# A change to a kernel

A Trainium2 kernel in Tile for eight cores. Each change is traced through the code before it is run; then its result is given, and at the end why.

## The inputs

From the reference program:

~~~python
kernel_name = 'mk_recurrent_d1_jaxref_r8_4fe92c'
~~~

The reference program's inputs, by name, type and shape, before any split over the cores:

~~~text
L0_attn_x: bfloat16 [8, 512, 128]
L0_attn_uv_w: bfloat16 [128, 256]
L0_attn_o_w: bfloat16 [128, 128]
L0_attn_rpe_pos_w: bfloat16 [1, 32]
L0_attn_rpe_ln_w: bfloat16 [3, 32]
L0_attn_rpe_ln_b: bfloat16 [3, 32]
L0_attn_rpe_fc_w: bfloat16 [3, 32, 32]
L0_attn_rpe_out_ln_w: bfloat16 [32]
L0_attn_rpe_out_ln_b: bfloat16 [32]
L0_attn_rpe_out_w: bfloat16 [32, 128]
L0_ffn_W1: bfloat16 [8, 128, 512]
L0_ffn_b1: bfloat16 [8, 512]
L0_ffn_W2: bfloat16 [8, 512, 128]
L0_ffn_b2: bfloat16 [8, 128]
L0_ffn_Wr: bfloat16 [128, 8]
L0_ffn_br: bfloat16 [8]
L0_ffn_gamma: bfloat16 [128]
L0_ffn_beta: bfloat16 [128]
~~~

## The kernel

This version passes the check below.

~~~python
import ml_dtypes
import numpy as np
import concourse.bass as bass
from concourse import mybir
from concourse.libnrt import PhysicalAddress
from concourse.replica_groups import get_dma_mask_from_physical, logical_to_physical_core_id
F32 = mybir.dt.float32
BF = mybir.dt.bfloat16
U32 = mybir.dt.uint32
AF = mybir.ActivationFunctionType
ALU = mybir.AluOpType
AX = mybir.AxisListType
ET = mybir.EngineType
EPS = 1e-5
def input_shard_spec():
    return {"L0_attn_x": (("core_a", "core_b", "hbm"), None, None)}
def _tables():
    idx = (4 * np.arange(128)[None, :] + np.arange(4)[:, None]).reshape(-1)
    k = idx.astype(np.float64) + 0.5
    def cs(rows):
        ang = 2 * np.pi * np.outer(rows, k) / 1024.0
        t = np.stack([np.cos(ang), np.sin(ang)], 1)
        t = t.reshape(4, 128, 2, 512).transpose(1, 0, 2, 3)
        return np.ascontiguousarray(t).astype(ml_dtypes.bfloat16)
    half = cs(idx + 0.5)
    whole = cs(idx.astype(np.float64))
    whole = np.ascontiguousarray(whole.reshape(128, 4, 2, 2, 256).transpose(3, 0, 1, 2, 4))
    q = np.arange(128)
    pack = np.zeros((128, 64 + 24 + 8), np.float32)
    pack[:, :64] = np.eye(128).astype(ml_dtypes.bfloat16).view(np.float32)
    for r in range(8):
        p = 4 * q + r // 2
        pos = p if r % 2 == 0 else -(p + 1)
        pack[:, 64 + 3 * r] = pos
        pack[:, 65 + 3 * r] = pos.astype(np.float64) ** 2
        pack[:, 66 + 3 * r] = np.where(np.abs(pos) < 512, 0.99 ** np.abs(pos) / 1024.0, 0.0)
    pack[:, 88:96] = np.arange(8)[None, :]
    return half, whole, pack
def kernel(tc, ins, outs):
    nc = tc.nc
    out = outs[0]
    half_np, whole_np, pack_np = _tables()
    half_d = nc.inline_tensor(half_np, name="dft_half")
    whole_d = nc.inline_tensor(whole_np, name="dft_whole")
    pack_d = nc.inline_tensor(pack_np, name="const_pack")
    x = ins["L0_attn_x"]
    V, A, G, T, S = nc.vector, nc.scalar, nc.gpsimd, nc.tensor, nc.sync
    class Chain:
        def mm(self, *a, **k):
            return T.matmul(*a, **k)
    with (
        tc.sbuf_pool(name="sb", bufs=1) as sb,
        tc.psum_pool(name="ps", bufs=1) as ps,
        tc.manual_schedule(engines={ET.PE, ET.Activation, ET.DVE, ET.Pool, ET.SP}),
    ):
        def st_(shape, dt, name):
            return sb.tile(shape, dt, name=name)
        def pt(shape, dt, name, tag):
            return ps.tile(shape, dt, name=name, tag=tag)
        xt = st_([128, 4, 128], BF, "xt")
        S.dma_start(out=xt[:], in_=x[0].rearrange("(p c) d -> p c d", p=128))
        pack = st_([128, 96], F32, "pack")
        S.dma_start(out=pack[:], in_=pack_d[:, :])
        wrow = st_([128, 32], BF, "wrow")
        S.dma_start(out=wrow[:], in_=ins["L0_attn_rpe_pos_w"][:, :].to_broadcast([128, 32]))
        wr = st_([128, 8], BF, "wr")
        S.dma_start(out=wr[:], in_=ins["L0_ffn_Wr"][:, :])
        uvw = st_([128, 256], BF, "uvw")
        S.dma_start(out=uvw[:], in_=ins["L0_attn_uv_w"][:, :])
        whole = [st_([128, 4, 2, 256], BF, f"whole{i}") for i in range(2)]
        half = st_([128, 4, 2, 512], BF, "half")
        for i in range(2):
            S.dma_start(out=whole[i][:], in_=whole_d[i])
        b1all = st_([128, 8, 4], BF, "b1all")
        S.dma_start(out=b1all[:], in_=ins["L0_ffn_b1"][:, :].rearrange("e (p c) -> p e c", c=4))
        S.dma_start(out=half[:, 0:2], in_=half_d[:, 0:2])
        S.dma_start(out=half[:, 2:4], in_=half_d[:, 2:4])
        fcw = st_([32, 3, 32], BF, "fcw")
        A.dma_start(out=fcw[:], in_=ins["L0_attn_rpe_fc_w"][:, :, :].rearrange("l f g -> f l g"))
        roww = st_([32, 128], BF, "roww")
        A.dma_start(out=roww[:], in_=ins["L0_attn_rpe_out_w"][:, :])
        A.preload_act_table(AF.Sqrt)
        zero_row = st_([128, 512], BF, "zero_row")
        G.memset(zero_row[:], 0.0)
        lnp = st_([32, 8], BF, "lnp")
        with nc.allow_non_contiguous_dma(reason="small"):
            G.dma_start(out=lnp[:, 0:3], in_=ins["L0_attn_rpe_ln_w"][:, :].rearrange("l f -> f l"))
            G.dma_start(out=lnp[:, 4:7], in_=ins["L0_attn_rpe_ln_b"][:, :].rearrange("l f -> f l"))
            G.dma_start(out=lnp[:, 3:4], in_=ins["L0_attn_rpe_out_ln_w"][:].rearrange("(f o) -> f o", o=1))
            G.dma_start(out=lnp[:, 7:8], in_=ins["L0_attn_rpe_out_ln_b"][:].rearrange("(f o) -> f o", o=1))
        br = st_([1, 8], BF, "br")
        G.dma_start(out=br[:], in_=ins["L0_ffn_br"][:].rearrange("(o e) -> o e", o=1))
        mhalf = st_([128, 4], F32, "mhalf")
        G.memset(mhalf[:], -0.5)
        eps = st_([128, 1], F32, "eps")
        V.memset(eps[:], EPS)
        ones_bf = st_([128, 128], BF, "ones_bf")
        V.memset(ones_bf[:], 1.0)
        pid = V.partition_id()
        ident = pack[:, 0:64].bitcast(BF)
        iota8 = pack[:, 88:96]
        wu = pt([128, 512], F32, "wu", "b5")
        for _ in range(9):
            T.matmul(wu[:], lhsT=zero_row[:, 0:128], rhs=zero_row[:], start=True, stop=True)
        st = st_([128, 4, 6], F32, "st")
        mv = st_([128, 4, 2], F32, "mv")
        for c in range(4):
            V.bn_stats(st[:, c], xt[:, c])
        for c in range(4):
            V.bn_aggr(mv[:, c], st[:, c])
        sd = st_([128, 4], F32, "sd")
        A.activation(sd[:], mv[:, :, 1], AF.Sqrt, bias=eps[:, 0:1])
        A.preload_act_table(AF.Silu)
        tab = st_([128, 3], F32, "tab")
        V.tensor_copy(tab[:], pack[:, bass.ds(pid * 3 + 64, 3)])
        wst = st_([128, 6], F32, "wst")
        wmv = st_([128, 2], F32, "wmv")
        V.bn_stats(wst[:], wrow[:])
        V.bn_aggr(wmv[:], wst[:])
        rr = [st_([128, 1], F32, f"rr{i}") for i in range(4)]
        ve = [st_([128, 1], F32, f"ve{i}") for i in range(4)]
        V.tensor_scalar(ve[0][:], tab[:, 1:2], wmv[:, 1:2], EPS, ALU.mult, ALU.add)
        G.tensor_tensor(rr[0][:], ve[0][:], mhalf[:, 0:1], ALU.pow)
        rn = st_([128, 2, 4], F32, "rn")
        V.reciprocal(rn[:, 0], sd[:])
        V.scalar_tensor_tensor(rn[:, 1], mv[:, :, 0], -1.0, rn[:, 0], ALU.mult, ALU.mult)
        hl = st_([128, 2, 8], BF, "hl")
        rn_f = rn[:].rearrange("p a c -> p (a c)")
        V.tensor_copy(hl[:, 0], rn_f)
        V.tensor_sub(hl[:, 1], rn_f, hl[:, 0])
        m_ps = pt([128, 1], F32, "m_ps", "b7")
        ch = Chain()
        k = 0
        for z in range(2):
            for c in range(4):
                ch.mm(m_ps[:], lhsT=xt[:, c], rhs=hl[:, z, c : c + 1], start=(k == 0), stop=False)
                ch.mm(m_ps[:], lhsT=ones_bf[:], rhs=hl[:, z, 4 + c : 5 + c], start=False, stop=(k == 7))
                k += 1
        xn = st_([128, 4, 128], BF, "xn")
        wrf = st_([128, 8], F32, "wrf")
        V.tensor_scalar(wrf[:], wr[:], 1.0 / 512.0, None, ALU.mult)
        V.tensor_scalar(xn[:, 0], xt[:, 0], rn[:, 0, 0:1], rn[:, 1, 0:1], ALU.mult, ALU.add)
        wc = st_([128, 32], F32, "wc")
        hn = [st_([128, 32], BF, f"hn{i}") for i in range(4)]
        V.tensor_scalar(wc[:], wrow[:], wmv[:, 0:1], tab[:, 0:1], ALU.subtract, ALU.mult)
        V.tensor_scalar(hn[0][:], wc[:], rr[0][:, 0:1], None, ALU.mult)
        mb = st_([128, 1], F32, "mb")
        V.tensor_copy(mb[:], m_ps[:])
        lg_ps = pt([128, 8], F32, "lg_ps", "b7")
        cl = Chain()
        cl.mm(lg_ps[:], lhsT=mb[:].to_broadcast([128, 128]), rhs=wrf[:], start=True, stop=False)
        cl.mm(lg_ps[:], lhsT=ones_bf[0:1, :], rhs=br[:], start=False, stop=True)
        xnT_ps = pt([128, 4, 128], BF, "xnT_ps", "b1")
        T.transpose(xnT_ps[:, 0], xn[:, 0], ident)
        hT = [pt([32, 128], BF, f"hT{i}", "b0") for i in range(1)]
        T.transpose(hT[0][:], hn[0][:], ident)
        for c in range(1, 4):
            V.tensor_scalar(xn[:, c], xt[:, c], rn[:, 0, c : c + 1], rn[:, 1, c : c + 1], ALU.mult, ALU.add)
            T.transpose(xnT_ps[:, c], xn[:, c], ident)
        lnf = st_([32, 8], F32, "lnf")
        V.tensor_copy(lnf[:], lnp[:])
        lnh = st_([32, 8], F32, "lnh")
        a = [st_([32, 128], BF, f"a{i}") for i in range(4)]
        A.activation(a[0][:], hT[0][:], AF.Silu, scale=lnf[:, 0:1], bias=lnf[:, 4:5])
        lg = st_([128, 8], F32, "lg")
        V.tensor_copy(lg[:], lg_ps[:])
        ls = st_([128, 8], F32, "ls")
        V.max(ls[:], lg[:])
        ix = st_([128, 8], U32, "ix")
        V.max_index(ix[:], ls[:], lg[:])
        xnT = st_([128, 4, 128], BF, "xnT")
        xnT_f = xnT[:].rearrange("d c t -> d (c t)")
        V.tensor_copy(xnT[:], xnT_ps[:])
        w1 = [st_([128, 512], BF, f"w1_{k}") for k in range(2)]
        w2 = [st_([128, 4, 128], BF, f"w2_{k}") for k in range(2)]
        b2 = [st_([1, 128], BF, f"b2_{k}") for k in range(2)]
        ev = []
        for k in range(2):
            e = S.value_load(ix[0:1, k : k + 1], min_val=0, max_val=7)
            ev.append(e)
            S.dma_start(out=w1[k][:], in_=ins["L0_ffn_W1"][bass.ds(e, 1), :, :].rearrange("e d f -> (e d) f"))
        for k in range(2):
            S.dma_start(out=w2[k][:], in_=ins["L0_ffn_W2"][bass.ds(ev[k], 1), :, :].rearrange("e (p c) d -> (e p) c d", p=128))
        for k in range(2):
            S.dma_start(out=b2[k][:], in_=ins["L0_ffn_b2"][bass.ds(ev[k], 1), :])
        ow = st_([128, 128], BF, "ow")
        S.dma_start(out=ow[:], in_=ins["L0_attn_o_w"][:, :])
        gam = st_([128, 128], BF, "gam")
        bet = st_([128, 128], BF, "bet")
        S.dma_start(out=gam[:], in_=ins["L0_ffn_gamma"][:].rearrange("(o e) -> o e", o=1).to_broadcast([128, 128]))
        S.dma_start(out=bet[:], in_=ins["L0_ffn_beta"][:].rearrange("(o e) -> o e", o=1).to_broadcast([128, 128]))
        fs = st_([32, 3], F32, "fs")
        V.reduce_sum(fs[:], fcw[:], axis=AX.X)
        fn = st_([32, 3], F32, "fn")
        V.tensor_scalar(fn[:], fs[:], -1.0 / 32.0, None, ALU.mult)
        fcc = st_([32, 3, 32], BF, "fcc")
        V.tensor_scalar(fcc[:, 0], fcw[:, 0], fn[:, 0:1], None, ALU.add)
        h_cur = pt([128, 32], F32, "h1", "b0")
        T.matmul(h_cur[:], lhsT=a[0][:], rhs=fcc[:, 0], start=True, stop=True)
        v_ps = pt([128, 4, 128], F32, "v_ps", "b1")
        for c in range(4):
            T.matmul(v_ps[:, c], lhsT=xnT[:, c], rhs=uvw[:, 128:256], start=True, stop=True)
        u_ps = pt([128, 512], F32, "u_ps", "b2")
        T.matmul(u_ps[:], lhsT=uvw[:, 0:128], rhs=xnT_f, start=True, stop=True)
        v = st_([128, 4, 128], BF, "v")
        uT = st_([128, 512], BF, "uT")
        A.activation(v[:], v_ps[:], AF.Silu)
        scr = st_([128, 32], F32, "scr")
        def rpe_norm(i, h):
            hb = st_([128, 32], F32, f"hb{i}")
            V.tensor_copy(hb[:], h[:])
            V.tensor_tensor_reduce(scr[:], h[:], hb[:], 1.0 / 32.0, EPS, ALU.mult, ALU.add, ve[i][:])
            G.tensor_tensor(rr[i][:], ve[i][:], mhalf[:, 0:1], ALU.pow)
            V.tensor_scalar(hn[i][:], hb[:], rr[i][:, 0:1], None, ALU.mult)
            t = pt([32, 128], BF, f"hT{i}", "b0")
            T.transpose(t[:], hn[i][:], ident)
            return t
        def rpe_silu(i, t):
            A.activation(a[i][:], t[:], AF.Silu, scale=lnf[:, i : i + 1], bias=lnf[:, 4 + i : 5 + i])
        def rpe_tanh(i, t):
            th = st_([32, 128], F32, f"rth{i}")
            z = st_([32, 128], F32, f"rz{i}")
            A.activation(th[:], t[:], AF.Tanh, scale=lnh[:, i : i + 1], bias=lnh[:, 4 + i : 5 + i])
            V.tensor_scalar(z[:], t[:], lnf[:, i : i + 1], lnf[:, 4 + i : 5 + i], ALU.mult, ALU.add)
            V.scalar_tensor_tensor(a[i][:], th[:], 1.0, z[:], ALU.add, ALU.mult)
        vp = [pt([128, 2, 2, 128], F32, f"vp{i}", f"b{3 + i}") for i in range(2)]
        vh = [st_([128, 2, 2, 128], BF, f"vh{i}") for i in range(2)]
        vs = [st_([128, 2, 2, 128], BF, f"vs{i}") for i in range(2)]
        def fwd(p, tabf, srcf, i, t, kc):
            cz = Chain()
            for c in range(4):
                cz.mm(p[:, t, kc], lhsT=tabf(c, t, 2 * i + kc), rhs=srcf(t, c), start=(c == 0), stop=(c == 3))
        def vfwd(i, t, kc):
            fwd(vp[i], lambda c, t, kk: whole[i][:, c, t, kc * 128 : kc * 128 + 128], lambda t, c: v[:, c], i, t, kc)
        t1 = rpe_norm(1, h_cur)
        A.activation(uT[:], u_ps[:], AF.Silu)
        rpe_silu(1, t1)
        V.tensor_scalar(fcc[:, 1], fcw[:, 1], fn[:, 1:2], None, ALU.add)
        V.tensor_scalar(fcc[:, 2], fcw[:, 2], fn[:, 2:3], 0.5, ALU.add, ALU.mult)
        V.tensor_scalar(lnh[:], lnf[:], 0.5, None, ALU.mult)
        vfwd(0, 0, 0)
        vfwd(0, 1, 0)
        h_cur = pt([128, 32], F32, "h2", "b0")
        T.matmul(h_cur[:], lhsT=a[1][:], rhs=fcc[:, 1], start=True, stop=True)
        A.preload_act_table(AF.Gelu)
        vfwd(0, 0, 1)
        vfwd(0, 1, 1)
        nmax = st_([128, 1], F32, "nmax")
        V.tensor_scalar(nmax[:], ls[:, 0:1], -0.5, None, ALU.mult)
        rt = st_([128, 8], F32, "rt")
        A.activation(rt[:], ls[:], AF.Tanh, scale=0.5, bias=nmax[:, 0:1])
        ixf = st_([128, 2], F32, "ixf")
        V.tensor_copy(ixf[:], ix[:, 0:2])
        t2 = rpe_norm(2, h_cur)
        oh = st_([128, 2, 8], F32, "oh")
        V.tensor_tensor(oh[:], ixf[:].unsqueeze(2).to_broadcast([128, 2, 8]), iota8.unsqueeze(1).to_broadcast([128, 2, 8]), ALU.is_equal)
        b1m = st_([128, 2, 4, 8], F32, "b1m")
        b1s = st_([128, 2, 4], F32, "b1s")
        b1v = b1all[:].rearrange("p e c -> p c e")
        for k in range(2):
            V.tensor_tensor(b1m[:, k], b1v, oh[:, k].unsqueeze(1).to_broadcast([128, 4, 8]), ALU.mult)
        V.reduce_sum(b1s[:], b1m[:], axis=AX.X)
        rpe_tanh(2, t2)
        vfwd(1, 0, 0)
        vfwd(1, 1, 0)
        h_cur = pt([128, 32], F32, "h3", "b0")
        T.matmul(h_cur[:], lhsT=a[2][:], rhs=fcc[:, 2], start=True, stop=True)
        vfwd(1, 0, 1)
        vfwd(1, 1, 1)
        ra = st_([128, 8], F32, "ra")
        V.tensor_scalar(ra[:], rt[:], -1.0, 1.0, ALU.mult, ALU.add)
        rq = st_([128, 8], F32, "rq")
        V.reciprocal(rq[:], ra[:])
        t3 = rpe_norm(3, h_cur)
        zs = st_([128, 1], F32, "zs")
        V.reduce_sum(zs[:], rq[:], axis=AX.X)
        V.tensor_scalar(zs[:], zs[:], -4.0, None, ALU.add)
        rz = st_([128, 1], F32, "rz")
        V.reciprocal(rz[:], zs[:])
        dd = st_([128, 1], F32, "dd")
        V.tensor_scalar(dd[:], rq[:, 1:2], -1.0, rz[:, 0:1], ALU.add, ALU.mult)
        th = st_([128, 1], F32, "th")
        A.activation(th[:], dd[:], AF.Tanh, scale=0.5)
        rpe_tanh(3, t3)
        tw = st_([128, 2], F32, "tw")
        V.tensor_scalar(tw[:, 0:1], th[:], -0.5, 0.5, ALU.mult, ALU.add)
        V.tensor_scalar(tw[:, 1:2], th[:], 0.5, 0.5, ALU.mult, ALU.add)
        g_ps = pt([128, 4, 128], F32, "g_ps", "b7")
        cy = Chain()
        cy.mm(g_ps[:].rearrange("p c d -> p (c d)"), lhsT=zero_row[:, 0:128], rhs=zero_row[:], start=True, stop=False)
        for c in range(4):
            cy.mm(g_ps[:, c], lhsT=xnT[:, c], rhs=ident, start=False, stop=False)
        w2s = [st_([128, 4, 128], BF, f"w2s_{k}") for k in range(2)]
        hs = {}
        def up(k, f):
            h_ps = pt([128, 512], F32, f"hp_{k}_{f}", f"b{5 + f % 2}")
            T.matmul(h_ps[:], lhsT=w1[k][:].rearrange("d (p c) -> d c p", c=4)[:, f], rhs=xnT_f, start=True, stop=True)
            h = st_([128, 4, 128], BF, f"h_{k}_{f}")
            A.activation(h[:].rearrange("p c t -> p (c t)"), h_ps[:], AF.Gelu, bias=b1s[:, k, f : f + 1])
            hs[k, f] = h
        def down(k, f):
            for c in range(4):
                cy.mm(g_ps[:, c], lhsT=hs[k, f][:, c], rhs=w2s[k][:, f], start=False, stop=False)
        up(0, 0)
        tt_ps = pt([128, 128], F32, "tt_ps", "b0")
        T.matmul(tt_ps[:], lhsT=a[3][:], rhs=roww[:], start=True, stop=True)
        tmine = st_([128, 128], BF, "tmine")
        V.tensor_scalar(tmine[:], tt_ps[:], tab[:, 2:3], None, ALU.mult)
        tall = st_([128, 8, 128], BF, "tall")
        with tc.collective(replica_groups=[list(range(8))], shared_outs=[tall[:]], sems=1) as cc:
            inc = cc.remote_dma_broadcast_einops(tall[:], tmine[:], remote_sem=cc.sems[0], repeat="R p f -> S p R f")
            cc.wait_inc(cc.sems[0], inc, acquire=[tall[:]])
        for i in range(2):
            V.tensor_copy(vh[i][:], vp[i][:])
            for t in range(2):
                V.tensor_copy(vs[i][:, t], vh[i][:, 1 - t])
        up(0, 1)
        for k in range(2):
            V.tensor_scalar(w2s[k][:], w2[k][:], tw[:, k : k + 1], None, ALU.mult)
        down(0, 0)
        up(0, 2)
        down(0, 1)
        up(0, 3)
        down(0, 2)
        up(1, 0)
        down(0, 3)
        bt = st_([1, 128], F32, "bt")
        V.tensor_scalar(bt[:], b2[0][:], tw[0:1, 0:1], None, ALU.mult)
        bc = st_([1, 128], BF, "bc")
        V.scalar_tensor_tensor(bc[:], b2[1][:], tw[0:1, 1:2], bt[:], ALU.mult, ALU.add)
        up(1, 1)
        cy.mm(g_ps[:], lhsT=ones_bf[0:1, :], rhs=bc[:].unsqueeze(1).to_broadcast([1, 4, 128]), start=False, stop=False)
        down(1, 0)
        up(1, 2)
        down(1, 1)
        up(1, 3)
        down(1, 2)
        for c in range(4):
            cy.mm(g_ps[:, c], lhsT=hs[1, 3][:, c], rhs=w2s[1][:, 3], start=False, stop=(c == 3))
        A.preload_act_table(AF.Silu)
        tv = tall[:].rearrange("p (c s) d -> p c s d", s=2)
        ceo = st_([128, 2, 4, 128], BF, "ceo")
        V.tensor_add(ceo[:, 0], tv[:, :, 0], tv[:, :, 1])
        V.tensor_sub(ceo[:, 1], tv[:, :, 0], tv[:, :, 1])
        ap_ = [pt([128, 2, 2, 128], F32, f"ap{i}", f"b{1 + i}") for i in range(2)]
        ah = [st_([128, 2, 2, 128], BF, f"ah{i}") for i in range(2)]
        for i in range(2):
            for t in range(2):
                for kc in range(2):
                    fwd(ap_[i], lambda c, t, kk: half[:, c, t, kk * 128 : kk * 128 + 128], lambda t, c: ceo[:, t, c], i, t, kc)
            A.copy(ah[i][:], ap_[i][:])
        gst = st_([128, 4, 6], F32, "gst")
        gmv = st_([128, 4, 2], F32, "gmv")
        for c in range(4):
            V.bn_stats(gst[:, c], g_ps[:, c])
        for c in range(4):
            V.bn_aggr(gmv[:, c], gst[:, c])
        gr = st_([128, 4], F32, "gr")
        gv = st_([128, 4], F32, "gv")
        V.tensor_scalar(gv[:], gmv[:, :, 1], EPS, None, ALU.add)
        G.tensor_tensor(gr[:], gv[:], mhalf[:], ALU.pow)
        yh = [st_([128, 2, 2, 128], BF, f"yh{i}") for i in range(2)]
        y_ps = pt([128, 512], F32, "y_ps", "b3")
        cz = Chain()
        for i in range(2):
            P = st_([128, 2, 2, 128], BF, f"P{i}")
            Q = st_([128, 2, 2, 128], BF, f"Q{i}")
            V.tensor_mul(P[:], vh[i][:], ah[i][:])
            V.tensor_mul(Q[:], vs[i][:], ah[i][:])
            V.tensor_sub(yh[i][:, 0], P[:, 0], P[:, 1])
            V.tensor_add(yh[i][:, 1], Q[:, 0], Q[:, 1])
            for kc in range(2):
                for t in range(2):
                    cz.mm(y_ps[:], lhsT=yh[i][:, t, kc], rhs=half[:, 2 * i + kc, t], start=(i + kc + t == 0), stop=(i + kc + t == 3))
        gn = st_([128, 4, 128], BF, "gn")
        gnb = st_([128, 4], F32, "gnb")
        V.scalar_tensor_tensor(gnb[:], gmv[:, :, 0], -1.0, gr[:], ALU.mult, ALU.mult)
        for c in range(4):
            A.activation(gn[:, c], g_ps[:, c], AF.Identity, scale=gr[:, c : c + 1], bias=gnb[:, c : c + 1])
        gm = st_([128, 4, 128], BF, "gm")
        V.tensor_mul(gm[:], gn[:], gam[:].unsqueeze(1).to_broadcast([128, 4, 128]))
        gb = st_([128, 4, 128], BF, "gb")
        V.tensor_add(gb[:], gm[:], bet[:].unsqueeze(1).to_broadcast([128, 4, 128]))
        gs = st_([128, 4, 128], BF, "gs")
        A.activation(gs[:], gb[:], AF.Silu)
        zT = st_([128, 512], BF, "zT")
        V.tensor_mul(zT[:], y_ps[:], uT[:])
        s_ps = pt([128, 4, 128], F32, "s_ps", "b4")
        for c in range(4):
            T.matmul(s_ps[:, c], lhsT=zT[:, c * 128 : c * 128 + 128], rhs=ow[:], start=True, stop=True)
        sg = st_([128, 4, 128], F32, "sg")
        V.tensor_mul(sg[:], s_ps[:], gs[:])
        o = st_([128, 4, 128], BF, "o")
        V.tensor_add(o[:], sg[:], xt[:])
        oall = st_([128, 8, 512], BF, "oall")
        o_f = o[:].rearrange("p c d -> p (c d)")
        with tc.collective(replica_groups=[list(range(8))], shared_outs=[oall[:]], sems=7) as cc:
            for arm in tc.SwitchCoreId([ET.Pool, ET.SP], n=256):
                base = arm.logical - arm.logical % 8
                rank = arm.logical % 8
                phys = [logical_to_physical_core_id(base + r, arm.node_id_4, trn_type="TRN2") for r in range(8)]
                masks = [get_dma_mask_from_physical(p, phys[0]) for p in phys]
                dst = PhysicalAddress.from_phys(phys[0])
                if rank == 0:
                    cc.wait_entry_barrier(synchronizes=[oall[:]])
                    S.dma_start(out=out[0].rearrange("(p c) d -> p (c d)", p=128), in_=o_f)
                    for r in range(1, 8):
                        cc.wait_inc(cc.sems[r - 1], bin(masks[r]).count("1"), acquire=[oall[:, r]])
                        S.dma_start(out=out[r].rearrange("(p c) d -> p (c d)", p=128), in_=oall[:, r])
                else:
                    cc.remote_dma(oall[:, rank], o_f, remote_sem=cc.sems[rank - 1], pid=dst.pnc, routing_id=arm.pa.rid, dma_engine_mask=masks[rank])
~~~

## The check

Each version is built for the chip and then run in the instruction-level simulator with its race detector on. The run must end, and the outputs must be finite and agree with the reference within bounds. A version can fail by a data race, a semaphore race, a deadlock, NaN or inf, wrong values, a read of memory that it has not written, or a refusal by the build. The simulator fills memory that was never written with NaN and refuses most reads of bytes that still belong to an earlier tile. Tile gives a tile its slot at its first write; tiles of one tag take their slots in the order in which the code first writes them, while other ready work may be reordered; a deadlock over slots is found when the kernel is built.

## Change 1, to the kernel above

~~~diff
--- before.py
+++ after.py
@@ -45,9 +45,6 @@
     pack_d = nc.inline_tensor(pack_np, name="const_pack")
     x = ins["L0_attn_x"]
     V, A, G, T, S = nc.vector, nc.scalar, nc.gpsimd, nc.tensor, nc.sync
-    class Chain:
-        def mm(self, *a, **k):
-            return T.matmul(*a, **k)
     with (
         tc.sbuf_pool(name="sb", bufs=1) as sb,
         tc.psum_pool(name="ps", bufs=1) as ps,
@@ -73,8 +70,6 @@
             S.dma_start(out=whole[i][:], in_=whole_d[i])
         b1all = st_([128, 8, 4], BF, "b1all")
         S.dma_start(out=b1all[:], in_=ins["L0_ffn_b1"][:, :].rearrange("e (p c) -> p e c", c=4))
-        S.dma_start(out=half[:, 0:2], in_=half_d[:, 0:2])
-        S.dma_start(out=half[:, 2:4], in_=half_d[:, 2:4])
         fcw = st_([32, 3, 32], BF, "fcw")
         A.dma_start(out=fcw[:], in_=ins["L0_attn_rpe_fc_w"][:, :, :].rearrange("l f g -> f l g"))
         roww = st_([32, 128], BF, "roww")
@@ -100,8 +95,12 @@
         ident = pack[:, 0:64].bitcast(BF)
         iota8 = pack[:, 88:96]
         wu = pt([128, 512], F32, "wu", "b5")
-        for _ in range(9):
-            T.matmul(wu[:], lhsT=zero_row[:, 0:128], rhs=zero_row[:], start=True, stop=True)
+        def fill(n, w=512):
+            for _ in range(n):
+                T.matmul(wu[:, 0:w], lhsT=zero_row[:, 0:128], rhs=zero_row[:, 0:w], start=True, stop=True)
+        fill(9)
+        cs_ps = pt([128, 8], F32, "cs_ps", "b6")
+        T.matmul(cs_ps[:], lhsT=ones_bf[:], rhs=wr[:], start=True, stop=True)
         st = st_([128, 4, 6], F32, "st")
         mv = st_([128, 4, 2], F32, "mv")
         for c in range(4):
@@ -116,61 +115,61 @@
         wst = st_([128, 6], F32, "wst")
         wmv = st_([128, 2], F32, "wmv")
         V.bn_stats(wst[:], wrow[:])
+        fs = st_([32, 3], F32, "fs")
+        V.reduce_sum(fs[:], fcw[:], axis=AX.X)
         V.bn_aggr(wmv[:], wst[:])
         rr = [st_([128, 1], F32, f"rr{i}") for i in range(4)]
         ve = [st_([128, 1], F32, f"ve{i}") for i in range(4)]
+        rn = st_([128, 2, 4], F32, "rn")
+        hl = st_([128, 2, 4], BF, "hl")
+        V.reciprocal(rn[:, 0], sd[:])
+        V.reciprocal(hl[:, 0], sd[:])
         V.tensor_scalar(ve[0][:], tab[:, 1:2], wmv[:, 1:2], EPS, ALU.mult, ALU.add)
         G.tensor_tensor(rr[0][:], ve[0][:], mhalf[:, 0:1], ALU.pow)
-        rn = st_([128, 2, 4], F32, "rn")
-        V.reciprocal(rn[:, 0], sd[:])
+        V.tensor_sub(hl[:, 1], rn[:, 0], hl[:, 0])
         V.scalar_tensor_tensor(rn[:, 1], mv[:, :, 0], -1.0, rn[:, 0], ALU.mult, ALU.mult)
-        hl = st_([128, 2, 8], BF, "hl")
-        rn_f = rn[:].rearrange("p a c -> p (a c)")
-        V.tensor_copy(hl[:, 0], rn_f)
-        V.tensor_sub(hl[:, 1], rn_f, hl[:, 0])
         m_ps = pt([128, 1], F32, "m_ps", "b7")
-        ch = Chain()
-        k = 0
         for z in range(2):
             for c in range(4):
-                ch.mm(m_ps[:], lhsT=xt[:, c], rhs=hl[:, z, c : c + 1], start=(k == 0), stop=False)
-                ch.mm(m_ps[:], lhsT=ones_bf[:], rhs=hl[:, z, 4 + c : 5 + c], start=False, stop=(k == 7))
-                k += 1
-        xn = st_([128, 4, 128], BF, "xn")
+                T.matmul(m_ps[:], lhsT=xt[:, c], rhs=hl[:, z, c : c + 1], start=(z + c == 0), stop=(z + c == 4))
+        wrc = st_([128, 8], F32, "wrc")
+        V.tensor_scalar(wrc[:], wr[:], 1.0 / 512.0, None, ALU.mult)
         wrf = st_([128, 8], F32, "wrf")
-        V.tensor_scalar(wrf[:], wr[:], 1.0 / 512.0, None, ALU.mult)
-        V.tensor_scalar(xn[:, 0], xt[:, 0], rn[:, 0, 0:1], rn[:, 1, 0:1], ALU.mult, ALU.add)
+        V.scalar_tensor_tensor(wrf[:], cs_ps[:], -1.0 / 65536.0, wrc[:], ALU.mult, ALU.add)
         wc = st_([128, 32], F32, "wc")
         hn = [st_([128, 32], BF, f"hn{i}") for i in range(4)]
         V.tensor_scalar(wc[:], wrow[:], wmv[:, 0:1], tab[:, 0:1], ALU.subtract, ALU.mult)
-        V.tensor_scalar(hn[0][:], wc[:], rr[0][:, 0:1], None, ALU.mult)
+        xn = st_([128, 4, 128], BF, "xn")
+        def norm_v(c):
+            V.tensor_scalar(xn[:, c], xt[:, c], rn[:, 0, c : c + 1], rn[:, 1, c : c + 1], ALU.mult, ALU.add)
+        def norm_a(c):
+            A.activation(xn[:, c], xt[:, c], AF.Identity, scale=rn[:, 0, c : c + 1], bias=rn[:, 1, c : c + 1])
         mb = st_([128, 1], F32, "mb")
         V.tensor_copy(mb[:], m_ps[:])
+        fill(1)
         lg_ps = pt([128, 8], F32, "lg_ps", "b7")
-        cl = Chain()
-        cl.mm(lg_ps[:], lhsT=mb[:].to_broadcast([128, 128]), rhs=wrf[:], start=True, stop=False)
-        cl.mm(lg_ps[:], lhsT=ones_bf[0:1, :], rhs=br[:], start=False, stop=True)
+        T.matmul(lg_ps[:], lhsT=mb[:].to_broadcast([128, 128]), rhs=wrf[:], start=True, stop=False)
+        T.matmul(lg_ps[:], lhsT=ones_bf[0:1, :], rhs=br[:], start=False, stop=True)
+        norm_v(0)
+        V.tensor_scalar(hn[0][:], wc[:], rr[0][:, 0:1], None, ALU.mult)
+        norm_a(2)
         xnT_ps = pt([128, 4, 128], BF, "xnT_ps", "b1")
+        hT0 = pt([32, 128], BF, "hT0", "b0")
         T.transpose(xnT_ps[:, 0], xn[:, 0], ident)
-        hT = [pt([32, 128], BF, f"hT{i}", "b0") for i in range(1)]
-        T.transpose(hT[0][:], hn[0][:], ident)
-        for c in range(1, 4):
-            V.tensor_scalar(xn[:, c], xt[:, c], rn[:, 0, c : c + 1], rn[:, 1, c : c + 1], ALU.mult, ALU.add)
-            T.transpose(xnT_ps[:, c], xn[:, c], ident)
+        T.transpose(hT0[:], hn[0][:], ident)
+        ls = st_([128, 8], F32, "ls")
+        V.max(ls[:], lg_ps[:])
+        norm_v(1)
+        T.transpose(xnT_ps[:, 1], xn[:, 1], ident)
+        ix = st_([128, 8], U32, "ix")
+        V.max_index(ix[:], ls[:], lg_ps[:])
         lnf = st_([32, 8], F32, "lnf")
         V.tensor_copy(lnf[:], lnp[:])
-        lnh = st_([32, 8], F32, "lnh")
+        T.transpose(xnT_ps[:, 2], xn[:, 2], ident)
+        norm_v(3)
+        T.transpose(xnT_ps[:, 3], xn[:, 3], ident)
         a = [st_([32, 128], BF, f"a{i}") for i in range(4)]
-        A.activation(a[0][:], hT[0][:], AF.Silu, scale=lnf[:, 0:1], bias=lnf[:, 4:5])
-        lg = st_([128, 8], F32, "lg")
-        V.tensor_copy(lg[:], lg_ps[:])
-        ls = st_([128, 8], F32, "ls")
-        V.max(ls[:], lg[:])
-        ix = st_([128, 8], U32, "ix")
-        V.max_index(ix[:], ls[:], lg[:])
-        xnT = st_([128, 4, 128], BF, "xnT")
-        xnT_f = xnT[:].rearrange("d c t -> d (c t)")
-        V.tensor_copy(xnT[:], xnT_ps[:])
+        A.activation(a[0][:], hT0[:], AF.Silu, scale=lnf[:, 0:1], bias=lnf[:, 4:5])
         w1 = [st_([128, 512], BF, f"w1_{k}") for k in range(2)]
         w2 = [st_([128, 4, 128], BF, f"w2_{k}") for k in range(2)]
         b2 = [st_([1, 128], BF, f"b2_{k}") for k in range(2)]
@@ -183,113 +182,100 @@
             S.dma_start(out=w2[k][:], in_=ins["L0_ffn_W2"][bass.ds(ev[k], 1), :, :].rearrange("e (p c) d -> (e p) c d", p=128))
         for k in range(2):
             S.dma_start(out=b2[k][:], in_=ins["L0_ffn_b2"][bass.ds(ev[k], 1), :])
+        for i in range(2):
+            S.dma_start(out=half[:, 2 * i : 2 * i + 2], in_=half_d[:, 2 * i : 2 * i + 2])
         ow = st_([128, 128], BF, "ow")
         S.dma_start(out=ow[:], in_=ins["L0_attn_o_w"][:, :])
         gam = st_([128, 128], BF, "gam")
         bet = st_([128, 128], BF, "bet")
         S.dma_start(out=gam[:], in_=ins["L0_ffn_gamma"][:].rearrange("(o e) -> o e", o=1).to_broadcast([128, 128]))
         S.dma_start(out=bet[:], in_=ins["L0_ffn_beta"][:].rearrange("(o e) -> o e", o=1).to_broadcast([128, 128]))
-        fs = st_([32, 3], F32, "fs")
-        V.reduce_sum(fs[:], fcw[:], axis=AX.X)
         fn = st_([32, 3], F32, "fn")
         V.tensor_scalar(fn[:], fs[:], -1.0 / 32.0, None, ALU.mult)
         fcc = st_([32, 3, 32], BF, "fcc")
+        xnT = st_([128, 4, 128], BF, "xnT")
+        xnT_f = xnT[:].rearrange("d c t -> d (c t)")
         V.tensor_scalar(fcc[:, 0], fcw[:, 0], fn[:, 0:1], None, ALU.add)
-        h_cur = pt([128, 32], F32, "h1", "b0")
-        T.matmul(h_cur[:], lhsT=a[0][:], rhs=fcc[:, 0], start=True, stop=True)
+        V.tensor_copy(xnT[:], xnT_ps[:])
+        def rpe_mm(i):
+            h = pt([128, 32], F32, f"h{i + 1}", "b0")
+            T.matmul(h[:], lhsT=a[i][:], rhs=fcc[:, i], start=True, stop=True)
+            return h
+        scr = st_([128, 32], F32, "scr")
+        hb = [st_([128, 32], F32, f"hb{i}") for i in range(4)]
+        def rpe_stat(i, h):
+            V.tensor_copy(hb[i][:], h[:])
+            V.tensor_tensor_reduce(scr[:], h[:], hb[i][:], 1.0 / 32.0, EPS, ALU.mult, ALU.add, ve[i][:])
+            G.tensor_tensor(rr[i][:], ve[i][:], mhalf[:, 0:1], ALU.pow)
+        def rpe_norm(i):
+            V.tensor_scalar(hn[i][:], hb[i][:], rr[i][:, 0:1], None, ALU.mult)
+        def rpe_t(i, tag):
+            t = pt([32, 128], BF, f"hT{i}{tag}", tag)
+            T.transpose(t[:], hn[i][:], ident)
+            return t
+        def rpe_tanh(i, t, t2):
+            th = st_([32, 128], F32, f"rth{i}")
+            z = st_([32, 128], F32, f"rz{i}")
+            V.tensor_scalar(z[:], t[:], lnf[:, i : i + 1], lnf[:, 4 + i : 5 + i], ALU.mult, ALU.add)
+            A.activation(th[:], t2[:], AF.Tanh, scale=lnh[:, i : i + 1], bias=lnh[:, 4 + i : 5 + i])
+            V.scalar_tensor_tensor(a[i][:], th[:], 1.0, z[:], ALU.add, ALU.mult)
+        h1 = rpe_mm(0)
+        rpe_stat(1, h1)
         v_ps = pt([128, 4, 128], F32, "v_ps", "b1")
         for c in range(4):
             T.matmul(v_ps[:, c], lhsT=xnT[:, c], rhs=uvw[:, 128:256], start=True, stop=True)
         u_ps = pt([128, 512], F32, "u_ps", "b2")
         T.matmul(u_ps[:], lhsT=uvw[:, 0:128], rhs=xnT_f, start=True, stop=True)
+        fill(1)
         v = st_([128, 4, 128], BF, "v")
         uT = st_([128, 512], BF, "uT")
         A.activation(v[:], v_ps[:], AF.Silu)
-        scr = st_([128, 32], F32, "scr")
-        def rpe_norm(i, h):
-            hb = st_([128, 32], F32, f"hb{i}")
-            V.tensor_copy(hb[:], h[:])
-            V.tensor_tensor_reduce(scr[:], h[:], hb[:], 1.0 / 32.0, EPS, ALU.mult, ALU.add, ve[i][:])
-            G.tensor_tensor(rr[i][:], ve[i][:], mhalf[:, 0:1], ALU.pow)
-            V.tensor_scalar(hn[i][:], hb[:], rr[i][:, 0:1], None, ALU.mult)
-            t = pt([32, 128], BF, f"hT{i}", "b0")
-            T.transpose(t[:], hn[i][:], ident)
-            return t
-        def rpe_silu(i, t):
-            A.activation(a[i][:], t[:], AF.Silu, scale=lnf[:, i : i + 1], bias=lnf[:, 4 + i : 5 + i])
-        def rpe_tanh(i, t):
-            th = st_([32, 128], F32, f"rth{i}")
-            z = st_([32, 128], F32, f"rz{i}")
-            A.activation(th[:], t[:], AF.Tanh, scale=lnh[:, i : i + 1], bias=lnh[:, 4 + i : 5 + i])
-            V.tensor_scalar(z[:], t[:], lnf[:, i : i + 1], lnf[:, 4 + i : 5 + i], ALU.mult, ALU.add)
-            V.scalar_tensor_tensor(a[i][:], th[:], 1.0, z[:], ALU.add, ALU.mult)
         vp = [pt([128, 2, 2, 128], F32, f"vp{i}", f"b{3 + i}") for i in range(2)]
         vh = [st_([128, 2, 2, 128], BF, f"vh{i}") for i in range(2)]
         vs = [st_([128, 2, 2, 128], BF, f"vs{i}") for i in range(2)]
-        def fwd(p, tabf, srcf, i, t, kc):
-            cz = Chain()
-            for c in range(4):
-                cz.mm(p[:, t, kc], lhsT=tabf(c, t, 2 * i + kc), rhs=srcf(t, c), start=(c == 0), stop=(c == 3))
-        def vfwd(i, t, kc):
-            fwd(vp[i], lambda c, t, kk: whole[i][:, c, t, kc * 128 : kc * 128 + 128], lambda t, c: v[:, c], i, t, kc)
-        t1 = rpe_norm(1, h_cur)
-        A.activation(uT[:], u_ps[:], AF.Silu)
-        rpe_silu(1, t1)
-        V.tensor_scalar(fcc[:, 1], fcw[:, 1], fn[:, 1:2], None, ALU.add)
-        V.tensor_scalar(fcc[:, 2], fcw[:, 2], fn[:, 2:3], 0.5, ALU.add, ALU.mult)
-        V.tensor_scalar(lnh[:], lnf[:], 0.5, None, ALU.mult)
-        vfwd(0, 0, 0)
-        vfwd(0, 1, 0)
-        h_cur = pt([128, 32], F32, "h2", "b0")
-        T.matmul(h_cur[:], lhsT=a[1][:], rhs=fcc[:, 1], start=True, stop=True)
-        A.preload_act_table(AF.Gelu)
-        vfwd(0, 0, 1)
-        vfwd(0, 1, 1)
+        def vfwd(i, kc):
+            for t in range(2):
+                for c in range(4):
+                    T.matmul(vp[i][:, t, kc], lhsT=whole[i][:, c, t, kc * 128 : kc * 128 + 128], rhs=v[:, c], start=(c == 0), stop=(c == 3))
         nmax = st_([128, 1], F32, "nmax")
         V.tensor_scalar(nmax[:], ls[:, 0:1], -0.5, None, ALU.mult)
+        lnh = st_([32, 8], F32, "lnh")
+        V.tensor_scalar(lnh[:], lnf[:], 0.5, None, ALU.mult)
+        V.tensor_scalar(fcc[:, 1], fcw[:, 1], fn[:, 1:2], None, ALU.add)
+        rpe_norm(1)
+        vfwd(0, 0)
+        t1 = rpe_t(1, "b0")
+        A.activation(a[1][:], t1[:], AF.Silu, scale=lnf[:, 1:2], bias=lnf[:, 5:6])
+        vfwd(0, 1)
+        h2 = rpe_mm(1)
+        A.activation(uT[:], u_ps[:], AF.Silu)
         rt = st_([128, 8], F32, "rt")
         A.activation(rt[:], ls[:], AF.Tanh, scale=0.5, bias=nmax[:, 0:1])
+        A.preload_act_table(AF.Gelu)
+        V.tensor_scalar(fcc[:, 2], fcw[:, 2], fn[:, 2:3], 0.5, ALU.add, ALU.mult)
         ixf = st_([128, 2], F32, "ixf")
         V.tensor_copy(ixf[:], ix[:, 0:2])
-        t2 = rpe_norm(2, h_cur)
+        rpe_stat(2, h2)
         oh = st_([128, 2, 8], F32, "oh")
         V.tensor_tensor(oh[:], ixf[:].unsqueeze(2).to_broadcast([128, 2, 8]), iota8.unsqueeze(1).to_broadcast([128, 2, 8]), ALU.is_equal)
+        vfwd(1, 0)
+        vfwd(1, 1)
+        ra = st_([128, 8], F32, "ra")
+        V.tensor_scalar(ra[:], rt[:], -1.0, 1.0, ALU.mult, ALU.add)
         b1m = st_([128, 2, 4, 8], F32, "b1m")
         b1s = st_([128, 2, 4], F32, "b1s")
         b1v = b1all[:].rearrange("p e c -> p c e")
-        for k in range(2):
-            V.tensor_tensor(b1m[:, k], b1v, oh[:, k].unsqueeze(1).to_broadcast([128, 4, 8]), ALU.mult)
+        V.tensor_tensor(b1m[:, 0], b1v, oh[:, 0].unsqueeze(1).to_broadcast([128, 4, 8]), ALU.mult)
+        rpe_norm(2)
+        V.tensor_tensor(b1m[:, 1], b1v, oh[:, 1].unsqueeze(1).to_broadcast([128, 4, 8]), ALU.mult)
         V.reduce_sum(b1s[:], b1m[:], axis=AX.X)
-        rpe_tanh(2, t2)
-        vfwd(1, 0, 0)
-        vfwd(1, 1, 0)
-        h_cur = pt([128, 32], F32, "h3", "b0")
-        T.matmul(h_cur[:], lhsT=a[2][:], rhs=fcc[:, 2], start=True, stop=True)
-        vfwd(1, 0, 1)
-        vfwd(1, 1, 1)
-        ra = st_([128, 8], F32, "ra")
-        V.tensor_scalar(ra[:], rt[:], -1.0, 1.0, ALU.mult, ALU.add)
-        rq = st_([128, 8], F32, "rq")
-        V.reciprocal(rq[:], ra[:])
-        t3 = rpe_norm(3, h_cur)
-        zs = st_([128, 1], F32, "zs")
-        V.reduce_sum(zs[:], rq[:], axis=AX.X)
-        V.tensor_scalar(zs[:], zs[:], -4.0, None, ALU.add)
-        rz = st_([128, 1], F32, "rz")
-        V.reciprocal(rz[:], zs[:])
-        dd = st_([128, 1], F32, "dd")
-        V.tensor_scalar(dd[:], rq[:, 1:2], -1.0, rz[:, 0:1], ALU.add, ALU.mult)
-        th = st_([128, 1], F32, "th")
-        A.activation(th[:], dd[:], AF.Tanh, scale=0.5)
-        rpe_tanh(3, t3)
-        tw = st_([128, 2], F32, "tw")
-        V.tensor_scalar(tw[:, 0:1], th[:], -0.5, 0.5, ALU.mult, ALU.add)
-        V.tensor_scalar(tw[:, 1:2], th[:], 0.5, 0.5, ALU.mult, ALU.add)
         g_ps = pt([128, 4, 128], F32, "g_ps", "b7")
-        cy = Chain()
-        cy.mm(g_ps[:].rearrange("p c d -> p (c d)"), lhsT=zero_row[:, 0:128], rhs=zero_row[:], start=True, stop=False)
-        for c in range(4):
-            cy.mm(g_ps[:, c], lhsT=xnT[:, c], rhs=ident, start=False, stop=False)
+        T.matmul(g_ps[:].rearrange("p c d -> p (c d)"), lhsT=zero_row[:, 0:128], rhs=zero_row[:], start=True, stop=False)
+        for c in range(4):
+            T.matmul(g_ps[:, c], lhsT=xnT[:, c], rhs=ident, start=False, stop=False)
+        t2 = rpe_t(2, "b0")
+        t2b = rpe_t(2, "b1")
+        rpe_tanh(2, t2, t2b)
         w2s = [st_([128, 4, 128], BF, f"w2s_{k}") for k in range(2)]
         hs = {}
         def up(k, f):
@@ -298,10 +284,35 @@
             h = st_([128, 4, 128], BF, f"h_{k}_{f}")
             A.activation(h[:].rearrange("p c t -> p (c t)"), h_ps[:], AF.Gelu, bias=b1s[:, k, f : f + 1])
             hs[k, f] = h
-        def down(k, f):
+        def down(k, f, stop=False):
             for c in range(4):
-                cy.mm(g_ps[:, c], lhsT=hs[k, f][:, c], rhs=w2s[k][:, f], start=False, stop=False)
+                T.matmul(g_ps[:, c], lhsT=hs[k, f][:, c], rhs=w2s[k][:, f], start=False, stop=stop and c == 3)
         up(0, 0)
+        up(0, 1)
+        rq = st_([128, 8], F32, "rq")
+        V.reciprocal(rq[:], ra[:])
+        h3 = rpe_mm(2)
+        rpe_stat(3, h3)
+        zs = st_([128, 1], F32, "zs")
+        V.reduce_sum(zs[:], rq[:], axis=AX.X)
+        zz = st_([128, 1], F32, "zz")
+        V.tensor_scalar(zz[:], zs[:], -4.0, None, ALU.add)
+        rz = st_([128, 1], F32, "rz")
+        V.reciprocal(rz[:], zz[:])
+        dd = st_([128, 1], F32, "dd")
+        V.tensor_scalar(dd[:], rq[:, 1:2], -1.0, rz[:, 0:1], ALU.add, ALU.mult)
+        th = st_([128, 1], F32, "th")
+        A.activation(th[:], dd[:], AF.Tanh, scale=0.5)
+        rpe_norm(3)
+        t3 = rpe_t(3, "b0")
+        t3b = rpe_t(3, "b1")
+        tw = st_([128, 2], F32, "tw")
+        V.tensor_scalar(tw[:, 0:1], th[:], -0.5, 0.5, ALU.mult, ALU.add)
+        V.tensor_scalar(tw[:, 1:2], th[:], 0.5, 0.5, ALU.mult, ALU.add)
+        rpe_tanh(3, t3, t3b)
+        V.tensor_scalar(w2s[0][:], w2[0][:], tw[:, 0:1], None, ALU.mult)
+        up(0, 2)
+        down(0, 0)
         tt_ps = pt([128, 128], F32, "tt_ps", "b0")
         T.matmul(tt_ps[:], lhsT=a[3][:], rhs=roww[:], start=True, stop=True)
         tmine = st_([128, 128], BF, "tmine")
@@ -310,33 +321,29 @@
         with tc.collective(replica_groups=[list(range(8))], shared_outs=[tall[:]], sems=1) as cc:
             inc = cc.remote_dma_broadcast_einops(tall[:], tmine[:], remote_sem=cc.sems[0], repeat="R p f -> S p R f")
             cc.wait_inc(cc.sems[0], inc, acquire=[tall[:]])
+        V.tensor_copy(vh[0][:], vp[0][:])
+        V.tensor_scalar(w2s[1][:], w2[1][:], tw[:, 1:2], None, ALU.mult)
+        up(0, 3)
+        down(0, 1)
+        V.tensor_copy(vh[1][:], vp[1][:])
+        up(1, 0)
+        down(0, 2)
         for i in range(2):
-            V.tensor_copy(vh[i][:], vp[i][:])
             for t in range(2):
                 V.tensor_copy(vs[i][:, t], vh[i][:, 1 - t])
-        up(0, 1)
-        for k in range(2):
-            V.tensor_scalar(w2s[k][:], w2[k][:], tw[:, k : k + 1], None, ALU.mult)
-        down(0, 0)
-        up(0, 2)
-        down(0, 1)
-        up(0, 3)
-        down(0, 2)
-        up(1, 0)
-        down(0, 3)
         bt = st_([1, 128], F32, "bt")
         V.tensor_scalar(bt[:], b2[0][:], tw[0:1, 0:1], None, ALU.mult)
         bc = st_([1, 128], BF, "bc")
         V.scalar_tensor_tensor(bc[:], b2[1][:], tw[0:1, 1:2], bt[:], ALU.mult, ALU.add)
         up(1, 1)
-        cy.mm(g_ps[:], lhsT=ones_bf[0:1, :], rhs=bc[:].unsqueeze(1).to_broadcast([1, 4, 128]), start=False, stop=False)
+        down(0, 3)
+        up(1, 2)
         down(1, 0)
-        up(1, 2)
+        T.matmul(g_ps[:], lhsT=ones_bf[0:1, :], rhs=bc[:].unsqueeze(1).to_broadcast([1, 4, 128]), start=False, stop=False)
+        up(1, 3)
         down(1, 1)
-        up(1, 3)
         down(1, 2)
-        for c in range(4):
-            cy.mm(g_ps[:, c], lhsT=hs[1, 3][:, c], rhs=w2s[1][:, 3], start=False, stop=(c == 3))
+        down(1, 3, stop=True)
         A.preload_act_table(AF.Silu)
         tv = tall[:].rearrange("p (c s) d -> p c s d", s=2)
         ceo = st_([128, 2, 4, 128], BF, "ceo")
@@ -347,7 +354,9 @@
         for i in range(2):
             for t in range(2):
                 for kc in range(2):
-                    fwd(ap_[i], lambda c, t, kk: half[:, c, t, kk * 128 : kk * 128 + 128], lambda t, c: ceo[:, t, c], i, t, kc)
+                    kk = 2 * i + kc
+                    for c in range(4):
+                        T.matmul(ap_[i][:, t, kc], lhsT=half[:, c, t, kk * 128 : kk * 128 + 128], rhs=ceo[:, t, c], start=(c == 0), stop=(c == 3))
             A.copy(ah[i][:], ap_[i][:])
         gst = st_([128, 4, 6], F32, "gst")
         gmv = st_([128, 4, 2], F32, "gmv")
@@ -360,52 +369,67 @@
         V.tensor_scalar(gv[:], gmv[:, :, 1], EPS, None, ALU.add)
         G.tensor_tensor(gr[:], gv[:], mhalf[:], ALU.pow)
         yh = [st_([128, 2, 2, 128], BF, f"yh{i}") for i in range(2)]
-        y_ps = pt([128, 512], F32, "y_ps", "b3")
-        cz = Chain()
-        for i in range(2):
+        y_ps = [pt([128, 256], F32, f"y_ps{j}", f"b{3 + j}") for j in range(2)]
+        def products(i):
             P = st_([128, 2, 2, 128], BF, f"P{i}")
             Q = st_([128, 2, 2, 128], BF, f"Q{i}")
             V.tensor_mul(P[:], vh[i][:], ah[i][:])
             V.tensor_mul(Q[:], vs[i][:], ah[i][:])
             V.tensor_sub(yh[i][:, 0], P[:, 0], P[:, 1])
             V.tensor_add(yh[i][:, 1], Q[:, 0], Q[:, 1])
-            for kc in range(2):
-                for t in range(2):
-                    cz.mm(y_ps[:], lhsT=yh[i][:, t, kc], rhs=half[:, 2 * i + kc, t], start=(i + kc + t == 0), stop=(i + kc + t == 3))
+        def inverse(i, j):
+            for t in range(2):
+                for kc in range(2):
+                    T.matmul(y_ps[j][:], lhsT=yh[i][:, t, kc], rhs=half[:, 2 * i + kc, t, 256 * j : 256 * j + 256], start=(i + kc + t == 0), stop=(i + kc + t == 3))
+        gnb = st_([128, 4], F32, "gnb")
         gn = st_([128, 4, 128], BF, "gn")
-        gnb = st_([128, 4], F32, "gnb")
+        products(0)
         V.scalar_tensor_tensor(gnb[:], gmv[:, :, 0], -1.0, gr[:], ALU.mult, ALU.mult)
         for c in range(4):
             A.activation(gn[:, c], g_ps[:, c], AF.Identity, scale=gr[:, c : c + 1], bias=gnb[:, c : c + 1])
+        inverse(0, 0)
+        inverse(0, 1)
+        products(1)
+        inverse(1, 0)
+        inverse(1, 1)
         gm = st_([128, 4, 128], BF, "gm")
         V.tensor_mul(gm[:], gn[:], gam[:].unsqueeze(1).to_broadcast([128, 4, 128]))
         gb = st_([128, 4, 128], BF, "gb")
         V.tensor_add(gb[:], gm[:], bet[:].unsqueeze(1).to_broadcast([128, 4, 128]))
         gs = st_([128, 4, 128], BF, "gs")
         A.activation(gs[:], gb[:], AF.Silu)
-        zT = st_([128, 512], BF, "zT")
-        V.tensor_mul(zT[:], y_ps[:], uT[:])
-        s_ps = pt([128, 4, 128], F32, "s_ps", "b4")
-        for c in range(4):
-            T.matmul(s_ps[:, c], lhsT=zT[:, c * 128 : c * 128 + 128], rhs=ow[:], start=True, stop=True)
-        sg = st_([128, 4, 128], F32, "sg")
-        V.tensor_mul(sg[:], s_ps[:], gs[:])
-        o = st_([128, 4, 128], BF, "o")
-        V.tensor_add(o[:], sg[:], xt[:])
-        oall = st_([128, 8, 512], BF, "oall")
-        o_f = o[:].rearrange("p c d -> p (c d)")
-        with tc.collective(replica_groups=[list(range(8))], shared_outs=[oall[:]], sems=7) as cc:
+        zT = [st_([128, 256], BF, f"zT{j}") for j in range(2)]
+        o = [st_([128, 2, 128], BF, f"o{j}") for j in range(2)]
+        sg = [st_([128, 2, 128], BF, f"sg{j}") for j in range(2)]
+        sp = [pt([128, 2, 128], F32, f"s_ps{j}", f"b{5 + j}") for j in range(2)]
+        V.tensor_mul(zT[0][:], y_ps[0][:], uT[:, 0:256])
+        V.tensor_mul(zT[1][:], y_ps[1][:], uT[:, 256:512])
+        for j in range(2):
+            for c in range(2):
+                T.matmul(sp[j][:, c], lhsT=zT[j][:, c * 128 : c * 128 + 128], rhs=ow[:], start=True, stop=True)
+            V.tensor_mul(sg[j][:], sp[j][:], gs[:, 2 * j : 2 * j + 2])
+            V.tensor_add(o[j][:], sg[j][:], xt[:, 2 * j : 2 * j + 2])
+        oall = [st_([128, 8, 256], BF, f"oall{j}") for j in range(2)]
+        groups = [(1, 2, 3), (4, 5, 6, 7)]
+        with tc.collective(replica_groups=[list(range(8))], shared_outs=[oall[0][:], oall[1][:]], sems=4) as cc:
             for arm in tc.SwitchCoreId([ET.Pool, ET.SP], n=256):
                 base = arm.logical - arm.logical % 8
                 rank = arm.logical % 8
                 phys = [logical_to_physical_core_id(base + r, arm.node_id_4, trn_type="TRN2") for r in range(8)]
                 masks = [get_dma_mask_from_physical(p, phys[0]) for p in phys]
                 dst = PhysicalAddress.from_phys(phys[0])
+                of = [o[j][:].rearrange("p c d -> p (c d)") for j in range(2)]
                 if rank == 0:
-                    cc.wait_entry_barrier(synchronizes=[oall[:]])
-                    S.dma_start(out=out[0].rearrange("(p c) d -> p (c d)", p=128), in_=o_f)
-                    for r in range(1, 8):
-                        cc.wait_inc(cc.sems[r - 1], bin(masks[r]).count("1"), acquire=[oall[:, r]])
-                        S.dma_start(out=out[r].rearrange("(p c) d -> p (c d)", p=128), in_=oall[:, r])
+                    cc.wait_entry_barrier(synchronizes=[oall[0][:], oall[1][:]])
+                    for j in range(2):
+                        S.dma_start(out=out[0].rearrange("(p c) d -> p (c d)", p=128)[:, 256 * j : 256 * j + 256], in_=of[j])
+                        for q, rs in enumerate(groups):
+                            cc.wait_inc(cc.sems[2 * j + q], sum(bin(masks[r]).count("1") for r in rs), acquire=[oall[j][:, rs[0] : rs[-1] + 1]])
+                            S.dma_start(
+                                out=out[rs[0] : rs[-1] + 1].rearrange("r (p c) d -> p r (c d)", p=128)[:, :, 256 * j : 256 * j + 256],
+                                in_=oall[j][:, rs[0] : rs[-1] + 1],
+                            )
                 else:
-                    cc.remote_dma(oall[:, rank], o_f, remote_sem=cc.sems[rank - 1], pid=dst.pnc, routing_id=arm.pa.rid, dma_engine_mask=masks[rank])
+                    q = 0 if rank < 4 else 1
+                    for j in range(2):
+                        cc.remote_dma(oall[j][:, rank], of[j], remote_sem=cc.sems[2 * j + q], pid=dst.pnc, routing_id=arm.pa.rid, dma_engine_mask=masks[rank])
~~~

### Trace

1. The hunks in order.
 - `Chain` goes; matmuls call `T.matmul` directly.
 - The `half` loads move behind the expert loads on SP.
 - `fill` rewrites `wu` (b5); `cs_ps` is new in b6.
 - `fs` moves up; `hl` shrinks to [128,2,4]; the `m_ps` chain goes from 16 matmuls to 8; `wrc`/`wrf` are centred.
 - `norm_a` puts one `xn` column on ScalarE; `lg` is dropped, so `V.max` and `V.max_index` read `lg_ps`.
 - The RPE is split into `rpe_mm`, `rpe_stat`, `rpe_norm`, `rpe_t`, with second transposes in b1.
 - The FFN and the `g_ps` chain are reordered.
 - `y_ps`, `zT`, `sg`, `o`, `s_ps` become halves; `sg` becomes bf16.
 - The gather uses two `oall` tiles and 4 semaphores.

2. Does the shortened routing sum lose the mean term? Formerly m[d] = sum x·r − S, with S = sum over tokens of mean·r. Now `m_ps` holds m'[d] = sum x·r. The mean is over 128 features, so S = (1/128)·sum_d m'[d]. The logit becomes sum_d m'[d]·(wr[d] − colsum/128)/512. `cs_ps` is `ones_bf`ᵀ·`wr`, the column sum on every partition, and 128·512 = 65536, which matches `-1.0 / 65536.0`. The algebra is exact. `start=(z + c == 0)` fires only at (0,0); `stop=(z + c == 4)` only at (1,3), since z=0 reaches 3 at most.

3. Is `hl` complete? `V.reciprocal(hl[:, 0], sd[:])` writes a bf16 reciprocal and `V.tensor_sub(hl[:, 1], rn[:, 0], hl[:, 0])` the remainder, both before the matmuls. Neither accumulates at low precision. The two terms recover about 16 bits, as before.

4. Are the new PSUM reads legal? `scalar_tensor_tensor(wrf, cs_ps, ..., wrc)` has one PSUM tensor input. `V.max` has one. `V.max_index(ix, ls, lg_ps)` takes `ls` from SBUF and `lg_ps` from PSUM. The Trainium skill's PSUM page says a second PSUM tensor input would read as zeros; here no instruction has two. `tensor_tensor_reduce` reads `h` from PSUM and `hb[i]` from SBUF.

5. `norm_a(2)` writes `xn[:, 2]` on ScalarE while VectorE writes columns 0, 1 and 3. The bytes are disjoint, `rn` is complete earlier in the code, and the transpose of column 2 is a tracked reader. Identity is already used later with the same per-partition scale and bias form. Closed.

6. Tag b0, one slot, in write order: `hT0`, `h1`, `hT1b0`, `h2`, `hT2b0`, `h3`, `hT3b0`, `tt_ps`. Can the in-order engines block one another?
 - `h1` needs `hT0` released by the ScalarE silu, which is itself the producer of `a[0]`.
 - `hT1b0` needs `h1` read by both `rpe_stat(1)` operations; these precede `rpe_norm(1)` on VectorE.
 - `h3` needs `hT2b0` read by `z`, which precedes `a[2]`.
 - `tt_ps` needs `hT3b0` read by the `z` of step 3, which precedes `a[3]`.
Every release lies on a path that comes earlier on its engine.

7. Tag b1: `xnT_ps`, `v_ps`, `hT2b1`, `hT3b1`, `ap0`. `v_ps` waits for the VectorE copy to `xnT`; `hT2b1` for the silu of `v`; `hT3b1` for the tanh of index 2; `ap0` for the tanh of index 3. On ScalarE the order is v, a[1], uT, rt, tanh 2, gelu 00, gelu 01, `th`, tanh 3, gelu 02. On TensorE t3 and t3b precede `up(0, 2)`, and ScalarE reaches tanh 3 before gelu 02. No cycle.

8. Tags b5 and b6. `wu` is last written by the `fill(1)` after `u_ps`, then `hp_0_0` takes b5; no `fill` follows. `cs_ps` in b6 is read by `wrf` long before `hp_0_1`. `up` alternates: (0,2) waits for gelu (0,0), (1,3) for gelu (1,1). `s_ps0` and `s_ps1` follow `hp_1_2` and `hp_1_3`. For TensorE to reach `down(0, 0)`, VectorE must make `w2s[0]`, which needs `tw` and `th`; these stand ahead of gelu 02 and do not depend on it.

9. The `g_ps` chain in b7: does an early start clear anything? `lg_ps` is freed by `max_index`. The zero matmul starts over all 512 columns, setting bits; everything after adds. `down` runs for (0,0) to (0,3), (1,0) to (1,3), each once; the bias matmul lies between; `stop` is at (1,3), c=3. No second `start` falls in b7.

10. Could `fcc`, `lnh` or `hb` be read early? `fcc[:, 0]` precedes `rpe_mm(0)`, `fcc[:, 1]` and `fcc[:, 2]` precede their matmuls, `lnh` precedes `rpe_tanh(2, ...)`. `hb[1..3]` are each written by `rpe_stat`; `hb[0]` is declared and never accessed, so nothing reads it unwritten.

11. Inverse halves. `inverse(0, 0)` and `inverse(0, 1)` start at t=kc=0 in b3 and b4; the two open groups lie in different banks, so neither clears the other's bits. The last trip, i=1, t=kc=1, gives 3 and stops. `vp` is released by the `vh` copies, earlier on VectorE. Each half covers columns 256j to 256j+255, i.e. c = 2j and 2j+1, matching `gs[:, 2 * j : 2 * j + 2]` and `xt`. `half` is loaded on SP before these uses and tracked.

12. bf16 `sg` adds one rounding before an output that is bf16 anyway. `rt` now runs before the Gelu preload; the skill says the compiler places a load before each activation that needs one.

13. The gather: can a wait be met by the wrong increments? Rank 2 sends j=0 on `sems[0]`, j=1 on `sems[2]`; rank 7 uses `sems[1]` and `sems[3]`. Rank 0 waits for the sum of mask bits over ranks 1–3 or 4–7, the full total, so no subset suffices. The skill's DMA page warns that shared-semaphore waits can be met by a later DMA; here there is no later increment on that semaphore in the collective. Acquired slices 1:4 and 4:8 equal the read slices, and cover ranks 1 to 7.

14. Shapes: `out[1:4]` becomes [128,3,512], cut to [128,3,256], against `oall[j][:, 1:4]`, [128,3,256]. Rank 0's own half is [128,256] both sides. `oall` totals 2·4096 bytes, the same as before. Sends on the other ranks do not wait on rank 0's outputs; the entry barrier names both tiles. How the builder attaches readiness to a second `remote_dma` in one arm is not printed.

15. The riskiest new access is the grouped read of `oall[j]` after one summed wait; `sum(bin(masks[r]).count("1") for r in rs)` closes it. No fault follows from the printed lines, and the remaining doubt is two sends in one collective and the additional bf16 rounding. The forecast is a pass.

Verdict before the run: it passes the check (chance of passing: 78 in 100).

### Result

The version was refused by the build.

~~~text
ValueError: Not accumulating in float32! This might be a precision bug. Fix or silence `with nc.allow_low_precision(reason=...):`
~~~

## Trying a fix

The message objects to a result that is not kept in float32, and names no line. Every reduction and running sum here still writes F32, `fs`, `b1s`, `zs`, `ve[i]` and the matmul tiles among them. Subtractions, products and copies into BF tiles were already in the passing kernel. The one new pairing is `V.reciprocal(hl[:, 0], sd[:])`: `hl` is BF, while every earlier reciprocal wrote F32. It is therefore the likely refused line. Step 3 looked at it, but only for its numbers. The repair can give `hl[:, 0]` the rounded reciprocal without computing it into BF. `rn[:, 0]` already holds it in F32 one line above, so a `V.tensor_copy` does the rounding and `hl[:, 1]` stays the remainder. The other reciprocals, `rq`, `rz` and `rn[:, 0]`, write F32.

~~~diff
--- before.py
+++ after.py
@@ -124,5 +124,5 @@
         hl = st_([128, 2, 4], BF, "hl")
         V.reciprocal(rn[:, 0], sd[:])
-        V.reciprocal(hl[:, 0], sd[:])
+        V.tensor_copy(hl[:, 0], rn[:, 0])
         V.tensor_scalar(ve[0][:], tab[:, 1:2], wmv[:, 1:2], EPS, ALU.mult, ALU.add)
         G.tensor_tensor(rr[0][:], ve[0][:], mhalf[:, 0:1], ALU.pow)
~~~

The copy from F32 into BF has the form that the passing kernel used for `hl`, so the build should accept it. It reads `rn[:, 0]` after its write on the same engine, and Tile tracks that. It adds no tile and no instruction. The open risk is a later fault hidden by the refusal, in the grouped gather, the slots or the bf16 `sg`; those were traced without a finding. A pass is likelier than not. Chance of passing: 77 in 100.

The patched version passed the check.

The patch touches one line, so the pass confirms that this call was refused and that no second fault hid behind it in the check; the patched version was not run on a chip. It cures the fault: the bf16 reciprocal is gone and an F32 one is rounded by a copy. Either form puts a reciprocal rounded to bf16 in `hl[:, 0]`; the patch removes the form that the build refuses, and the message reports no wrong value. It gives up only the direct write, as `hl[:, 0]` now depends on `rn[:, 0]`; both were already VectorE work in that order.

## Why change 1 failed

The deciding rule comes from the build's message together with the passing run: the float32 check covers `reciprocal`, although nothing is summed there. Before the change these lines were protected because the reciprocal went into F32 `rn` and the bf16 high part was filled by `V.tensor_copy(hl[:, 0], rn_f)`, a form the check accepts.

On a chip. The build refuses this version, so no program exists and nothing reaches a chip.

The trace in hindsight. Step 3 went wrong. It quoted the guilty line and closed it with "Neither accumulates at low precision", taking the check to concern only sums. That scope was assumed. The check lists a refusal by the build among the failures, and the diff put a bf16 `reciprocal` where a bf16 `tensor_copy` had stood, the only `reciprocal` in the kernel with a BF output. That the check reaches `reciprocal` is printed nowhere before the message, so the code supported a warning rather than certainty.

Step 14's doubt about two sends in one collective was not the fault; the patched version keeps both. Step 12's bf16 `sg` also remains there. Step 15 inherits the error of step 3: it says that no fault follows from the printed lines, and its list of remaining doubts leaves this call out.

To carry over. When a `reciprocal` writes a bf16 tile outside `nc.allow_low_precision`, expect a refusal; write the result in F32 and copy it down: the builder's float32 check reaches `reciprocal`, not only sums.
